# A change to a kernel

A Trainium2 kernel in raw Bass. Each change is traced through the code before it is run; then its result is given, and at the end why.

## The inputs

The reference program's inputs, by name, type and shape:

~~~text
x: float32 [8, 256, 512]
cond_2048: float32 [8, 512]
L0_cond_Wq: float32 [256, 256]
L0_cond_Wk: float32 [256, 256]
L0_cond_Wv: float32 [256, 256]
L0_cond_b: float32 [1]
L0_ffn_gate_W_packed: int32 [4096, 256]
L0_ffn_gate_scales: float32 [4096, 16]
L0_ffn_up_W_packed: int32 [4096, 256]
L0_ffn_up_scales: float32 [4096, 16]
L0_ffn_down_W_packed: int32 [512, 2048]
L0_ffn_down_scales: float32 [512, 128]
~~~

## The kernel

This version passes the check below. Parts that the changes do not touch are left out, as marked.

~~~python
from contextlib import ExitStack
import concourse.bass as bass
import numpy as np
from concourse import mybir
P = 128
B, C, T = 8, 256, 512
F = 4096
NHEAD, DH = 16, 16
CK = C // P
TT = T // P
BLOCK = 32
QUADS = NHEAD // 4
UNIT_HEADS = P // DH
SEED_ROW = 64
MAX_ROW = 96
STACK_ROWS = 98
SEED_Q = 1024.0
MASK_K = 32768.0
MAX_K = 16.0
SCORE_SCALE = DH ** -0.5
Y_SCALE = 64.0
W_SCALE = 64.0
I_SCALE = 64.0
CODE_SCALE = 2.0 ** 14
GROUPS = 4
UNITS = F // P // GROUPS
CHUNKS = B * C // 512
WORDS = 2 * P + 2 * P + 256
DQ_STEPS = 4
STACK_DMAS = 5
def build(nc, x, mask, bias, wq, wk, wv, packed, scales, out):
    f32, f16, u32 = mybir.dt.float32, mybir.dt.float16, mybir.dt.uint32
    ALU, ACT, AX = mybir.AluOpType, mybir.ActivationFunctionType, mybir.AxisListType
    ctx = ExitStack()
    with ctx:
        def sb(name, shape, dt):
            return ctx.enter_context(nc.sbuf_tensor(name, shape, dt))
        def ps(name, shape, dt):
            return ctx.enter_context(nc.psum_tensor(name, shape, dt))
        def sem(name):
            return ctx.enter_context(nc.semaphore(name))
        y_hi = sb("y_hi", [P, TT, B * C], f16)
        y_lo = sb("y_lo", [P, TT, B * C], f16)
# ... lines 44 to 48 left out
        dq_mag = sb("dq_mag", [P, WORDS], u32)
        dq_w = sb("dq_w", [P, 2, WORDS], f32)
        big = sb("big", [P, 8192], f32)
        p_exp = big[:, :].rearrange("p (a h k q) -> p a h k q", a=2, h=4, k=2)
        acc = big[:, :].rearrange("p (r h) -> p r h", h=T)
        wide = sb("wide", [P, 2 * UNITS * 2 * WORDS], f16)
        half = UNITS * 2 * WORDS
        w_odd = [wide[:, i * half:(i + 1) * half].rearrange("p (u e w) -> p u e w", u=UNITS, e=2) for i in range(2)]
        stack = NHEAD * T
        q_stack = wide[:, 0:stack].rearrange("p (h q) -> p h q", q=T)
        k_stack = wide[:, stack:2 * stack].rearrange("p (h q) -> p h q", q=T)
        v_words = TT * NHEAD * 32
        v_rows = wide[:, 2 * stack:2 * stack + 2 * v_words].bitcast(f32).rearrange(
            "p (k h d) -> p k h d", k=TT, h=NHEAD)
# ... lines 63 to 72 left out
        y_f = sb("y_f", [P, TT, 64], f32)
        y_rec = sb("y_rec", [P, TT, 4], f32)
        maxima = sb("maxima", [P, 2, 16], f32)
        max_rows = [sb("max_hi", [16, P], f16), sb("max_lo", [16, P], f16)]
# ... lines 77 to 92 left out
        seed_dram = nc.dram_tensor("seed_rows", [B, 3, T], f16, kind="Internal").ap()
        qk_dram = nc.dram_tensor("qk_parts", [2, 4, DH, UNIT_HEADS, T], f16, kind="Internal").ap()
        psum = ps("psum", [P, 8, 512], f32)
        p_score, p_max, p_av, p_misc = psum[:, 0:4, :], psum[:, 4:6, :], psum[:, 6, :], psum[:, 7, :]
# ... lines 97 to 103 left out
        setup = sem("setup")
        fixed = sem("fixed")
# ... lines 106 to 115 left out
        qk_lo = sem("qk_lo")
# ... lines 117 to 119 left out
        stack_in = [sem("stack_in0"), sem("stack_in1")]
        max_mm = sem("max_mm")
        max_red = sem("max_red")
# ... lines 123 to 125 left out
        max_in = sem("max_in")
        score_mm = sem("score_mm")
        exp_done = sem("exp_done")
        av_done = sem("av_done")
# ... lines 130 to 133 left out
        y_hi_s = sem("y_hi_s")
        y_lo_s = sem("y_lo_s")
# ... lines 136 to 154 left out
        block = ctx.enter_context(nc.Block())
        AHEAD = 10
        PLAN = (
            "A2 m A3 m AO m F1 S0a S1a V1a X d0 m m S2a V1b V1h m S3a m Y S0b MT MH XH YN m m ML S1b A0 m "
            "m A1 m S2b m S3b m Q0a m Q0b m Q0h Q0l",
            "A2 m S0a m d1 K0a K0b m ws K0h S1a m S2a m A3 K0l AO m m S3a Y m MT MH ML S0b m S1b m Q1a YN "
            "m Q1b Q1h m S2b Q1l A0 m m A1 m S3b m",
            "S0a d2 K1a m S1a m K1b K1h m S2a m F0 K1l S3a m A2 m d3 A3 MT AO m MH m S0b ML Y m S1b m V0a "
            "YN m S2b m S3b A0 m m A1 m m",
            "S0a m S1a m A2 m m V0b S2a V0h m m A3 m AO S3a m MT m S0b m Y YN MH m ML S1b m S2b A0 m S3b "
            "U m A1 m m wh",
        )
        WORK = ("Q0", "K0", "Q1", "K1", "V0", "V1")
        def plan(g, first, last):
            tile = AHEAD + sum(steps.split().count("m") for steps in PLAN[:g])
            for step in PLAN[g].split():
                if step in ("A2", "A3", "AO", "Y", "YN") and first and g == 0:
                    continue
                if step in ("MT", "MH", "ML") and last and g == QUADS - 1:
                    continue
                if last and (step in ("X", "XH", "F0") or step[0:2] in WORK and step[0:2] != "V1"):
                    continue
                if step == "m":
                    quad, at = 1 + tile // 16, tile % 16
                    tile += 1
                    if not (last and quad >= QUADS):
                        yield step, (quad, at)
                else:
                    yield step, None
        def of_batch(b, g):
            return (b, g) if g < 4 else (b + 1, g - 4)
        def batches(eng, body):
            body(0, True, False)
            with eng.Fori(1, B - 1) as b:
                body(b, False, False)
            body(B - 1, False, True)
        def wait_from(eng, sem, value):
            if not isinstance(value, int) or value > 0:
                eng.wait_ge(sem, value)
        def chunks(eng, body):
            for g in range(GROUPS):
                if g == 0:
                    body(0, 0)
                with eng.Fori(1 if g == 0 else 0, CHUNKS) as t:
                    body(g, t)
        def wait_apart(eng, spare, sem, value):
            eng.wait_ge(sem, value)
            eng.reg_mov(spare, 0)
        def unit_of(w, u):
            return w[:, u] if isinstance(u, int) else w[:, bass.ds(u, 1)].rearrange("p u e w -> p (u e) w")
        def pair(value):
            return float(np.array([value, value], np.float16).view(np.float32)[0])
        def load_x(sp, b):
            sp.dma_start(x_in, x[b].rearrange("(k p) t -> p k t", p=P)).then_inc(x_loaded, 16)
        def load_unit(sp, n, count):
            wait_from(sp, w_f_s, count)
            sp.dma_start(dq_packed[:, :], packed[n]).then_inc(dq_in, 16)
            sp.dma_start(dq_scales[:, :], scales[n].unsqueeze(1).broadcast_to([8, 16, WORDS])).then_inc(dq_in, 16)
        def store_qk(sp, b, u, side):
            sp.wait_ge(qk_lo, 4 * b + 2 * u + side + 1)
            for n in (2 * side, 2 * side + 1):
                sp.dma_start(qk_dram[u, n].rearrange("r h q -> h r q"), parts[:, u, n]).then_inc(qk_out[u], 16)
        def fill_stack(sp, b, u, first):
            sp.wait_ge(qk_out[u], 64 * b + 64)
            if not first:
                sp.wait_ge(score_mm, 32 * (b - 1) + 16 * u + 16)
            heads = slice(u * UNIT_HEADS, (u + 1) * UNIT_HEADS)
            for j in range(2):
                rows = slice(j * 2 * DH, (j + 1) * 2 * DH)
                sp.dma_start(q_stack[rows, heads, :],
                             qk_dram[u, j:j + 1].broadcast_to([2, DH, UNIT_HEADS, T])).then_inc(stack_in[u], 16)
                sp.dma_start(k_stack[rows, heads, :], qk_dram[u, 2:4]).then_inc(stack_in[u], 16)
            sp.dma_start(k_stack[SEED_ROW:SEED_ROW + 3, heads, :],
                         seed_dram[b].unsqueeze(1).broadcast_to([3, UNIT_HEADS, T])).then_inc(stack_in[u], 16)
        def move_max(sp, b, g):
            sp.wait_ge(max_lo_s, 4 * b + g + 1)
            for i in range(2):
                sp.dma_start(q_stack[MAX_ROW + i:MAX_ROW + i + 1, 4 * g:4 * g + 4, :].rearrange(
                    "o h (t q) -> o (h t) q", q=P), max_rows[i][:, :]).then_inc(max_in, 16)
        def weight_f(pool, n):
            pool.wait_ge(dq_step, DQ_STEPS * n + DQ_STEPS)
            pool.wait_ge(scaled, n + 1)
            wait_from(pool, w_lo_s, n)
            nc.gpsimd.tensor_tensor(dq_w[:, :, :], dq_code[:, :].bitcast(f16).rearrange("p (w e) -> p e w", e=2),
                                    dq_scales[:, :].unsqueeze(1).broadcast_to([P, 2, WORDS]),
                                    ALU.mult).then_inc(w_f_s, 1)
        def weight_scale(act, n):
            act.wait_ge(dq_in, 32 * n + 32)
            nc.scalar.activation(dq_scales[:, :], dq_scales[:, :], ACT.Copy,
                                 scale=CODE_SCALE * W_SCALE).then_inc(scaled, 1)
        def weight_lo(pool, n, w, u):
            wait_apart(pool, pool_spare, w_hi_s, n + 1)
            nc.gpsimd.tensor_tensor(unit_of(w[1], u), dq_w[:, :, :], unit_of(w[0], u),
                                    ALU.subtract).then_inc(w_lo_s, 1)
        def weight_hi(act, n, w, u):
            wait_apart(act, act_spare, w_f_s, n + 1)
            nc.scalar.copy(unit_of(w[0], u), dq_w[:, :, :]).then_inc(w_hi_s, 1)
# ... lines 252 to 270 left out
        def _(sp):
            load_x(sp, 0)
            for i, w in enumerate((wq, wk, wv)):
                sp.dma_start(w_proj[i], w.rearrange("(k p) o -> p k o", p=P)).then_inc(proj_in[i], 16)
            load_unit(sp, 0, 0)
            sp.wait_ge(setup, 3)
            sp.wait_ge(fixed, 2)
            sp.dma_start(seed_dram, seed).then_inc(seed_out, 16)
            store_qk(sp, 0, 0, 0)
            store_qk(sp, 0, 0, 1)
            sp.wait_ge(seed_out, 16)
            fill_stack(sp, 0, 0, True)
            move_max(sp, 0, 0)
            def body(b, first, last):
                for g in range(QUADS):
                    for step, _ in plan(g, first, last):
                        if step == "ML":
                            move_max(sp, *of_batch(b, g + 1))
                        elif step == "X":
                            sp.wait_ge(x_lo_s, b + 1)
                            if first:
                                sp.wait_ge(v_proj, 1)
                            load_x(sp, b + 1)
                        elif step[0:2] in WORK and step[0] != "V" and step[2] == "l":
                            store_qk(sp, b + 1, int(step[1]), "QK".index(step[0]))
                        elif step == "F0":
                            fill_stack(sp, b + 1, 0, False)
                        elif step == "F1":
                            fill_stack(sp, b, 1, first)
                        elif step == "U":
                            load_unit(sp, b + 1, b + 1)
            batches(sp, body)
            sp.wait_ge(av_done, 8 * B)
            for r in range(CHUNKS):
                sp.dma_start(acc[:, 4 * r:4 * r + 4, :],
                             x.rearrange("b (k p) t -> p (b k) t", p=P)[:, 4 * r:4 * r + 4, :]).then_inc(acc_in, 16)
            with sp.Fori(UNITS + 1, GROUPS * UNITS) as n:
                load_unit(sp, n, n)
            for r in range(4 * CHUNKS):
                sp.wait_ge(acc_add, 4 * (GROUPS - 1) * CHUNKS + r + 1)
                sp.dma_start(out[r * P:(r + 1) * P, :], acc[:, r, :]).then_inc(stored, 16)
            sp.wait_ge(stored, 16 * 4 * CHUNKS)
        @block.gpsimd
        def _(pool):
            nc.gpsimd.memset(k_stack[SEED_ROW:MAX_ROW, :, :].bitcast(f32), 0.0).then_inc(fixed, 1)
            pool.wait_ge(fixed, 1)
            nc.gpsimd.memset(k_stack[MAX_ROW:STACK_ROWS, :, :].bitcast(f32), pair(MAX_K)).then_inc(fixed, 1)
            pool.wait_ge(fixed, 2)
            nc.gpsimd.memset(v_rows[:, :, :, :], 0.0).then_inc(fixed, 1)
            pool.wait_ge(fixed, 3)
            nc.gpsimd.memset(v_rows[:, :, :, DH:DH + 1], 1.0 / Y_SCALE).then_inc(fixed, 1)
            pool.wait_ge(fixed, 4)
            nc.gpsimd.memset(ident[:, :], 0.0).then_inc(ident_in, 1)
            pool.wait_ge(ident_in, 1)
            nc.gpsimd.affine_select(out=ident[:, :], in_=ident[:, :], compare_op=ALU.not_equal, fill=1.0, base=0,
                                    pattern=[[-1, P]], channel_multiplier=1).then_inc(ident_in, 1)
            def split_y(b, g):
                q = 4 * b + g
                cols = bass.ds(b * C + g * 64, 64)
                wait_apart(pool, pool_spare, y_norm, q + 1)
                nc.gpsimd.tensor_copy(y_hi[:, :, cols], y_f[:, :, :]).then_inc(y_hi_s, 1)
                wait_apart(pool, pool_spare, y_hi_s, q + 1)
                nc.gpsimd.tensor_tensor(y_lo[:, :, cols], y_f[:, :, :], y_hi[:, :, cols],
                                        ALU.subtract).then_inc(y_lo_s, 1)
            def x_low(b):
                pool.wait_ge(x_hi_s, b + 1)
                nc.gpsimd.tensor_tensor(x_parts[1][:, :, :], x_in, x_parts[0][:, :, :],
                                        ALU.subtract).then_inc(x_lo_s, 1)
            x_low(0)
            def body(b, first, last):
                for g in range(QUADS):
                    for step, _ in plan(g, first, last):
                        if step == "YN":
                            split_y(*((b, g - 1) if g else (b - 1, 3)))
                        elif step == "XH":
                            x_low(b + 1)
                        elif step == "d3":
                            weight_f(pool, b)
                        elif step == "wh":
                            weight_lo(pool, b, weights[0], b)
            batches(pool, body)
            split_y(B - 1, 3)
            for g in range(GROUPS - 1):
                with pool.Fori(0, CHUNKS) as t:
                    for i in range(2):
                        weight_f(pool, (g + 1) * UNITS + 2 * t + i)
                        weight_lo(pool, (g + 1) * UNITS + 2 * t + i, weights[(g + 1) % 2], 2 * t + i)
        @block.scalar
        def _(act):
            def qk_part(b, side, u, first, bank):
                n = 4 * b + 2 * u + side
                if not first:
# ... lines 363 to 366 left out
                scale = (1.0 if first else 1.0 / W_SCALE) if side else any_now[:, :]
                nc.scalar.activation(qk[side][u][0], bank, ACT.Copy, scale=scale).then_inc(qk_hi, 1)
            def v_part(b, u, first, scale):
                act.wait_ge(v_proj, 2 * b + u + 1)
                if not first:
                    act.wait_ge(av_done, 8 * (b - 1) + 4 * u + 4)
                nc.scalar.activation(v_rows[:, :, u * UNIT_HEADS:(u + 1) * UNIT_HEADS, 0:DH],
                                     p_misc.rearrange("p (k h d) -> p k h d", k=TT, h=UNIT_HEADS),
                                     ACT.Copy, scale=scale).then_inc(v_ready, 1)
            def x_high(b):
                act.wait_ge(x_loaded, 16 * b + 16)
                wait_from(act, v_proj, 2 * b)
                nc.scalar.copy(x_parts[0][:, :, :], x_in).then_inc(x_hi_s, 1)
            def max_part(b, g, first):
                q = 4 * b + g
                act.wait_ge(max_t, q + 1)
                if not (first and g == 0):
                    act.wait_ge(max_in, 32 * q)
                nc.scalar.activation(max_rows[0][:, :], p_misc[0:16, 0:P], ACT.Copy,
                                     scale=-1.0 / MAX_K).then_inc(max_hi_s, 1)
            act.dma_start(mask_all[:, 0:T], mask[0].partition_broadcast(P)).then_inc(mask_in, 16)
            act.dma_start(mask_b, mask).then_inc(seed_in, 16)
# ... lines 389 to 392 left out
            for u in range(2):
                for side in range(2):
                    qk_part(0, side, u, True, psum[:, 2 * u + side, :])
            act.wait_ge(fixed, 4)
            v_part(0, 0, True, 1.0)
            x_high(0)
# ... lines 399 to 401 left out
            store_qk(act, 0, 1, 0)
            store_qk(act, 0, 1, 1)
            max_part(0, 0, True)
            def body(b, first, last):
                for g in range(QUADS):
                    q = 4 * b + g
                    for step, arg in plan(g, first, last):
                        if step[0] == "S":
                            h, a = int(step[1]), "ab".index(step[2])
                            act.wait_ge(score_mm, 8 * q + 4 * a + h + 1)
                            wait_from(act, av_done, 2 * q - 1 + a)
                            nc.scalar.activation(p_exp[:, a, h], p_score[:, 2 * (h % 2):2 * (h % 2) + 2, :], ACT.Exp,
                                                 scale=SCORE_SCALE).then_inc(exp_done, 1)
                        elif step == "AO":
                            copy_av(q - 1)
                        elif step == "MH":
                            max_part(*of_batch(b, g + 1), False)
                        elif step[0:2] in WORK and step[2] == "h":
                            u = int(step[1])
                            if step[0] == "V":
                                v_part(b + 1 - u, u, first and u == 1, 1.0 / W_SCALE)
                            else:
                                qk_part(b + 1, "QK".index(step[0]), u, False, p_misc)
                        elif step == "XH":
                            x_high(b + 1)
                        elif step == "ws":
                            weight_scale(act, b)
                        elif step == "wh":
                            weight_hi(act, b, weights[0], b)
            def copy_av(q):
                act.wait_ge(av_done, 2 * q + 2)
                wait_from(act, y_t, q)
                nc.scalar.copy(av_sb[:, :], p_av).then_inc(av_out, 1)
            batches(act, body)
            copy_av(4 * B - 1)
# ... lines 437 to 457 left out
            chunks(act, chunk)
        @block.vector
        def _(dve):
            nc.vector.memset(q_stack[SEED_ROW:MAX_ROW, :, :].bitcast(f32), pair(SEED_Q)).then_inc(setup, 1)
            dve.wait_ge(mask_in, 16)
            nc.vector.reduce_max(any_now[:, :], mask_all[:, 0:T], AX.X).then_inc(any_set, 1)
            dve.wait_ge(seed_in, 32)
            nc.vector.reduce_max(any_b, mask_b, AX.X).then_inc(dve_own, 1)
            nc.vector.tensor_scalar(mask_s, mask_b, 1.0, MASK_K, ALU.subtract, ALU.mult).then_inc(dve_own, 1)
            nc.vector.tensor_scalar(bias_s, bias_b, 1.0 / (SCORE_SCALE * SEED_Q), None, ALU.mult).then_inc(dve_own, 1)
            dve.wait_ge(dve_own, 3)
            nc.vector.tensor_scalar(seed[:, 0, :], mask_s, any_b, None, ALU.mult).then_inc(dve_own, 1)
            nc.vector.tensor_scalar(bias_s, bias_s, any_b, None, ALU.mult).then_inc(dve_own, 1)
            dve.wait_ge(dve_own, 5)
            nc.vector.tensor_copy(bias_hi, bias_s).then_inc(dve_own, 1)
            dve.wait_ge(dve_own, 6)
            nc.vector.tensor_tensor(bias_lo, bias_s, bias_hi, ALU.subtract).then_inc(dve_own, 1)
            nc.vector.tensor_scalar(mask_s, mask_b, 0.0, None, ALU.mult).then_inc(dve_own, 1)
            dve.wait_ge(dve_own, 8)
            nc.vector.tensor_scalar(seed[:, 1, :], mask_s, bias_hi, None, ALU.add).then_inc(setup, 1)
            nc.vector.tensor_scalar(seed[:, 2, :], mask_s, bias_lo, None, ALU.add).then_inc(setup, 1)
            def qk_part(b, side, u, bank, first):
                n = 4 * b + 2 * u + side
                dve.wait_ge(qk_hi, n + 1)
                scale = (1.0 if first else 1.0 / W_SCALE) if side else any_now[:, :]
                nc.vector.scalar_tensor_tensor(out=qk[side][u][1], in0=bank, scalar=scale, in1=qk[side][u][0],
                                               op0=ALU.mult, op1=ALU.subtract).then_inc(qk_lo, 1)
            def reduce_maximum(b, g, n):
                q = 4 * b + g
                if n == 0:
                    wait_from(dve, max_t, q - 1)
                dve.wait_ge(max_mm, 16 * q + n + 1)
                nc.vector.reduce_max(maxima[:, g % 2, n:n + 1], p_max[:, n % 2, :], AX.X).then_inc(max_red, 1)
            def max_part(b, g):
                q = 4 * b + g
                dve.wait_ge(max_hi_s, q + 1)
                nc.vector.scalar_tensor_tensor(out=max_rows[1][:, :], in0=p_misc[0:16, 0:P], scalar=-1.0 / MAX_K,
                                               in1=max_rows[0][:, :], op0=ALU.mult,
                                               op1=ALU.subtract).then_inc(max_lo_s, 1)
            def normalise(q):
                dve.wait_ge(y_t, q + 1)
                nc.vector.reciprocal(y_rec[:, :, :], y_rows[:, :, :, DH]).then_inc(y_rec_s, 1)
                dve.wait_ge(y_rec_s, q + 1)
                wait_from(dve, y_lo_s, q)
                nc.vector.tensor_tensor(y_f[:, :, :].rearrange("p k (h d) -> p k h d", h=4), y_rows[:, :, :, 0:DH],
                                        y_rec[:, :, :].unsqueeze(3).broadcast_to([P, TT, 4, DH]),
# ... lines 504 to 510 left out
            for i in range(3):
                dve.wait_ge(wp_hi_s, i + 1)
                nc.vector.scalar_tensor_tensor(out=w_parts[i][1], in0=w_proj[i], scalar=W_SCALE, in1=w_parts[i][0],
                                               op0=ALU.mult, op1=ALU.subtract).then_inc(wp_lo_s, 1)
            dve.wait_ge(dve_own, 9)
            nc.vector.tensor_scalar(any_key[:, :], any_key[:, :], 1.0 / W_SCALE, None, ALU.mult).then_inc(dve_own, 1)
            dve.wait_ge(dve_own, 10)
            for n in range(16):
                reduce_maximum(0, 0, n)
            max_part(0, 0)
            for n in range(AHEAD):
                reduce_maximum(0, 1, n)
            def body(b, first, last):
                if not last:
                    nc.vector.tensor_copy(any_now[:, :], any_key[:, bass.ds(b + 1, 1)]).then_inc(any_set, 1)
                for g in range(QUADS):
                    for step, arg in plan(g, first, last):
                        if step == "m":
                            reduce_maximum(*of_batch(b, arg[0]), arg[1])
                        elif step == "ML":
                            max_part(*of_batch(b, g + 1))
                        elif step == "YN":
                            normalise(4 * b + g - 1)
                        elif step[0:2] in WORK and step[2] == "l":
                            qk_part(b + 1, "QK".index(step[0]), int(step[1]), p_misc, False)
                        elif step[0] == "d":
                            decode(dve, b, int(step[1]))
# ... lines 538 to 566 left out
        def _(pe):
# ... lines 568 to 572 left out
            def first_v():
                for t in range(TT):
                    for k in range(CK):
                        last = nc.tensor.matmul(p_misc[:, t * P:(t + 1) * P], x_in[:, k, t * P:(t + 1) * P],
                                                w_proj[2][:, k, 0:P], start=(k == 0), stop=(k == CK - 1))
                last.then_inc(v_proj, 1)
            def project_qk(side, u, k):
                for n, (i, j) in enumerate(((0, 0), (0, 1), (1, 0))):
                    last = nc.tensor.matmul(p_misc, w_parts[side][i][:, k, u * P:(u + 1) * P], x_parts[j][:, k, :],
                                            start=(k == 0 and n == 0), stop=(k == CK - 1 and n == 2))
                if k == CK - 1:
                    last.then_inc(qk_proj, 1)
            def project_v(u, i):
                for t in (2 * i, 2 * i + 1):
                    for k in range(CK):
                        for n, (a, c) in enumerate(((0, 0), (0, 1), (1, 0))):
                            last = nc.tensor.matmul(p_misc[:, t * P:(t + 1) * P], x_parts[a][:, k, t * P:(t + 1) * P],
                                                    w_parts[2][c][:, k, u * P:(u + 1) * P],
                                                    start=(k == 0 and n == 0), stop=(k == CK - 1 and n == 2))
                if i == 1:
                    last.then_inc(v_proj, 1)
            def max_tile(b, g, n):
                if n == 0:
                    pe.wait_ge(stack_in[g // 2], 16 * STACK_DMAS * b + 16 * STACK_DMAS)
                wait_from(pe, max_red, 16 * (4 * b + g) + n - 1)
                h, t = 4 * g + n // 4, n % 4
                nc.tensor.matmul(p_max[:, n % 2, :], q_stack[0:MAX_ROW, h, t * P:(t + 1) * P],
                                 k_stack[0:MAX_ROW, h, :], start=True, stop=True).then_inc(max_mm, 1)
            def transpose_maxima(b, g):
                pe.wait_ge(max_red, 16 * (4 * b + g) + 16)
                nc.tensor.transpose(p_misc[0:16, 0:P], maxima[:, g % 2, :], ident[:, :]).then_inc(max_t, 1)
            def scores(b, g, h, a):
                n = 8 * (4 * b + g) + 4 * a + h
                if h == 0 and a == 0:
                    pe.wait_ge(max_in, 32 * (4 * b + g) + 32)
                wait_from(pe, exp_done, n - 1)
                for j in range(2):
                    k = 2 * a + j
                    last = nc.tensor.matmul(p_score[:, 2 * (h % 2) + j, :],
                                            k_stack[0:STACK_ROWS, 4 * g + h, k * P:(k + 1) * P],
                                            q_stack[0:STACK_ROWS, 4 * g + h, :], start=True, stop=True)
                last.then_inc(score_mm, 1)
            def product_v(b, g, k):
                q, a, j = 4 * b + g, k // 2, k % 2
                if j == 0:
                    pe.wait_ge(exp_done, 8 * q + 4 * a + 4)
                if k == 0:
                    pe.wait_ge(v_ready, 2 * b + g // 2 + 1)
                    wait_from(pe, y_norm, q)
                for h in range(4):
                    last = nc.tensor.matmul(p_av[32 * h:32 * h + 32, :], v_rows[:, k, 4 * g + h, :],
                                            p_exp[:, a, h, j, :], start=(k == 0), stop=(k == TT - 1))
                if j == 1:
                    last.then_inc(av_done, 1)
            def transpose_y(q):
                pe.wait_ge(av_out, q + 1)
                for t in range(TT):
                    last = nc.tensor.transpose(p_av[:, t * P:(t + 1) * P], av_sb[:, t * P:(t + 1) * P], ident[:, :])
                last.then_inc(y_t, 1)
            pe.wait_ge(x_loaded, 16)
            for u in range(2):
                for side in range(2):
                    pe.wait_ge(proj_in[side], 16)
                    first_qk(side, u, psum[:, 2 * u + side, :])
            pe.wait_ge(proj_in[2], 16)
            first_v()
            for n in range(16):
                max_tile(0, 0, n)
            pe.wait_ge(v_ready, 1)
            pe.wait_ge(ident_in, 2)
            transpose_maxima(0, 0)
            for n in range(AHEAD):
                max_tile(0, 1, n)
            def three_products(dst, w, cols, i, t, tiles=range(TT)):
                rows = bass.ds(t * 512, 512)
                for k in tiles:
                    c = slice(cols + k // 2 * P, cols + k // 2 * P + P)
                    nc.tensor.matmul(dst, w[0][:, i, k % 2, c], y_hi[:, k, rows], start=(k == 0), stop=False)
                    nc.tensor.matmul(dst, w[0][:, i, k % 2, c], y_lo[:, k, rows], start=False, stop=False)
                    last = nc.tensor.matmul(dst, w[1][:, i, k % 2, c], y_hi[:, k, rows], start=False,
                                            stop=(k == TT - 1))
                return last
            def first_gate_up(n):
                if n == 0:
                    pe.wait_ge(max_red, 16 * 4 * B)
                    pe.wait_ge(y_lo_s, 8)
                    pe.wait_ge(w_lo_s, 1)
                dst = (p_gate, p_up)[n // TT][0]
                done = three_products(dst, weights[0], 2 * P * (n // TT), 0, 0, (n % TT,))
                if n % TT == TT - 1:
                    done.then_inc((gate_mm, up_mm)[n // TT], 1)
            def body(b, first, last):
                misc = (max_lo_s, 4 * b + 1)
                for g in range(QUADS):
                    q = 4 * b + g
                    for step, arg in plan(g, first, last):
                        if step[0] == "S":
                            scores(b, g, int(step[1]), "ab".index(step[2]))
                            if last and g == QUADS - 1:
                                first_gate_up(4 * "ab".index(step[2]) + int(step[1]))
                        elif step == "m":
                            max_tile(*of_batch(b, arg[0]), arg[1])
                        elif step in ("A2", "A3"):
                            product_v(*((b, g - 1) if g else (b - 1, 3)), int(step[1]))
                        elif step in ("A0", "A1"):
                            product_v(b, g, int(step[1]))
                        elif step == "Y":
                            transpose_y(q - 1)
                        elif step == "MT":
                            pe.wait_ge(*misc)
                            transpose_maxima(*of_batch(b, g + 1))
                            misc = (max_lo_s, q + 2)
                        elif step[0:2] in WORK and step[2] in "ab":
                            u, piece = int(step[1]), "ab".index(step[2])
                            if piece == 0:
                                pe.wait_ge(*misc)
                            if step == "V1a":
                                pe.wait_ge(wp_lo_s, 3)
                                pe.wait_ge(x_lo_s, b + 1)
                            if step == "Q0a":
                                pe.wait_ge(x_lo_s, b + 2)
                            if step[0] == "V":
                                project_v(u, piece)
                                misc = (v_ready, 2 * (b + 1 - u) + u + 1)
                            else:
                                side = "QK".index(step[0])
                                project_qk(side, u, piece)
                                misc = (qk_lo, 4 * (b + 1) + 2 * u + side + 1)
            batches(pe, body)
            product_v(B - 1, 3, 2)
            product_v(B - 1, 3, 3)
# ... lines 704 to 747 left out
def by_parity(a, axis):
    shape = a.shape
    a = a.reshape(*shape[:axis], shape[axis] // 256, 128, 2, *shape[axis + 1:])
    return a.swapaxes(axis + 1, axis + 2).reshape(shape)
def kernel(**inputs):
# ... lines 753 to 776 left out
    args = {k: nc.dram_tensor(k, v.shape, mybir.dt.from_np(v.dtype), kind="ExternalInput").ap()
            for k, v in arrays.items()}
    out = nc.dram_tensor("out", (B * C, T), mybir.dt.float32, kind="ExternalOutput").ap()
# ... lines 780 to 784 left out
~~~

## The check

Each version is built for the chip and then run in the instruction-level simulator with its race detector on. The run must end, and the outputs must be finite and agree with the reference within bounds. A version can fail by a data race, a semaphore race, a deadlock, NaN or inf, wrong values, a read of memory that it has not written, or a refusal by the build. The simulator fills memory that was never written with NaN and refuses most reads of bytes that still belong to an earlier tile.

## Change 1, to the kernel above

~~~diff
--- before.py
+++ after.py
@@ -11,9 +11,11 @@
 BLOCK = 32
 QUADS = NHEAD // 4
 UNIT_HEADS = P // DH
-SEED_ROW = 64
-MAX_ROW = 96
-STACK_ROWS = 98
+HALF = 64
+SLOTS = NHEAD // 2
+SEED_ROW = 48
+MAX_ROW = 51
+STACK_ROWS = 53
 SEED_Q = 1024.0
 MASK_K = 32768.0
 MAX_K = 16.0
@@ -27,7 +29,8 @@
 CHUNKS = B * C // 512
 WORDS = 2 * P + 2 * P + 256
 DQ_STEPS = 4
-STACK_DMAS = 5
+STACK_DMAS = 10
+MAX_DMAS = 4
 def build(nc, x, mask, bias, wq, wk, wv, packed, scales, out):
     f32, f16, u32 = mybir.dt.float32, mybir.dt.float16, mybir.dt.uint32
     ALU, ACT, AX = mybir.AluOpType, mybir.ActivationFunctionType, mybir.AxisListType
@@ -49,14 +52,14 @@
         dq_mag = sb("dq_mag", [P, WORDS], u32)
         dq_w = sb("dq_w", [P, 2, WORDS], f32)
         big = sb("big", [P, 8192], f32)
-        p_exp = big[:, :].rearrange("p (a h k q) -> p a h k q", a=2, h=4, k=2)
+        p_exp = big[:, :].rearrange("p (k e i q) -> p k e i q", k=TT, e=2, i=2)
         acc = big[:, :].rearrange("p (r h) -> p r h", h=T)
         wide = sb("wide", [P, 2 * UNITS * 2 * WORDS], f16)
         half = UNITS * 2 * WORDS
         w_odd = [wide[:, i * half:(i + 1) * half].rearrange("p (u e w) -> p u e w", u=UNITS, e=2) for i in range(2)]
         stack = NHEAD * T
-        q_stack = wide[:, 0:stack].rearrange("p (h q) -> p h q", q=T)
-        k_stack = wide[:, stack:2 * stack].rearrange("p (h q) -> p h q", q=T)
+        q_stack = wide[:, 0:stack].rearrange("p (b s q) -> p b s q", b=2, q=T)
+        k_stack = wide[:, stack:2 * stack].rearrange("p (b s q) -> p b s q", b=2, q=T)
         v_words = TT * NHEAD * 32
         v_rows = wide[:, 2 * stack:2 * stack + 2 * v_words].bitcast(f32).rearrange(
             "p (k h d) -> p k h d", k=TT, h=NHEAD)
@@ -155,14 +158,14 @@
         block = ctx.enter_context(nc.Block())
         AHEAD = 10
         PLAN = (
-            "A2 m A3 m AO m F1 S0a S1a V1a X d0 m m S2a V1b V1h m S3a m Y S0b MT MH XH YN m m ML S1b A0 m "
-            "m A1 m S2b m S3b m Q0a m Q0b m Q0h Q0l",
-            "A2 m S0a m d1 K0a K0b m ws K0h S1a m S2a m A3 K0l AO m m S3a Y m MT MH ML S0b m S1b m Q1a YN "
-            "m Q1b Q1h m S2b Q1l A0 m m A1 m S3b m",
-            "S0a d2 K1a m S1a m K1b K1h m S2a m F0 K1l S3a m A2 m d3 A3 MT AO m MH m S0b ML Y m S1b m V0a "
-            "YN m S2b m S3b A0 m m A1 m m",
-            "S0a m S1a m A2 m m V0b S2a V0h m m A3 m AO S3a m MT m S0b m Y YN MH m ML S1b m S2b A0 m S3b "
-            "U m A1 m m wh",
+            "X F1 A2 m S00 m A3 m S01 AO m V1a m S10 m V1b V1h S11 m Y d0 m MT S20 m MH YN m ML S21 m m XH A0 S30 m "
+            "Q0a m Q0b Q0h m S31 m Q0l A1 m m",
+            "A2 m S00 m A3 m S01 AO m d1 K0a m S10 m K0b K0h ws S11 m Y m K0l MT S20 m MH YN m ML S21 m Q1a m A0 S30 m "
+            "Q1b Q1h m F0 m S31 m Q1l A1 m m",
+            "A2 m S00 m A3 m S01 AO m d2 K1a m S10 m K1b K1h S11 m Y m K1l MT S20 m MH YN m ML S21 m d3 m A0 S30 m "
+            "V0a m m S31 m A1 m m",
+            "A2 m S00 m A3 m S01 AO m V0b V0h m S10 m S11 m Y m MT S20 m MH YN m ML G1 S21 m U m A0 S30 m "
+            "m m S31 m A1 m wh m",
         )
         WORK = ("Q0", "K0", "Q1", "K1", "V0", "V1")
         def plan(g, first, last):
@@ -172,7 +175,9 @@
                     continue
                 if step in ("MT", "MH", "ML") and last and g == QUADS - 1:
                     continue
-                if last and (step in ("X", "XH", "F0") or step[0:2] in WORK and step[0:2] != "V1"):
+                if step == "F1" and not first:
+                    continue
+                if last and (step in ("X", "XH", "F0", "G1") or step[0:2] in WORK and step[0:2] != "V1"):
                     continue
                 if step == "m":
                     quad, at = 1 + tile // 16, tile % 16
@@ -183,11 +188,13 @@
                     yield step, None
         def of_batch(b, g):
             return (b, g) if g < 4 else (b + 1, g - 4)
+        def of_side(side, g):
+            return side if g < 4 else 1 - side
+        def head_of(g, e, i):
+            return 8 * (g // 2) + 4 * e + 2 * (g % 2) + i
         def batches(eng, body):
-            body(0, True, False)
-            with eng.Fori(1, B - 1) as b:
-                body(b, False, False)
-            body(B - 1, False, True)
+            for b in range(B):
+                body(b, b % 2, b == 0, b == B - 1)
         def wait_from(eng, sem, value):
             if not isinstance(value, int) or value > 0:
                 eng.wait_ge(sem, value)
@@ -214,23 +221,27 @@
             sp.wait_ge(qk_lo, 4 * b + 2 * u + side + 1)
             for n in (2 * side, 2 * side + 1):
                 sp.dma_start(qk_dram[u, n].rearrange("r h q -> h r q"), parts[:, u, n]).then_inc(qk_out[u], 16)
-        def fill_stack(sp, b, u, first):
+        def fill_stack(sp, b, side, u, again):
             sp.wait_ge(qk_out[u], 64 * b + 64)
-            if not first:
-                sp.wait_ge(score_mm, 32 * (b - 1) + 16 * u + 16)
-            heads = slice(u * UNIT_HEADS, (u + 1) * UNIT_HEADS)
-            for j in range(2):
-                rows = slice(j * 2 * DH, (j + 1) * 2 * DH)
-                sp.dma_start(q_stack[rows, heads, :],
-                             qk_dram[u, j:j + 1].broadcast_to([2, DH, UNIT_HEADS, T])).then_inc(stack_in[u], 16)
-                sp.dma_start(k_stack[rows, heads, :], qk_dram[u, 2:4]).then_inc(stack_in[u], 16)
-            sp.dma_start(k_stack[SEED_ROW:SEED_ROW + 3, heads, :],
-                         seed_dram[b].unsqueeze(1).broadcast_to([3, UNIT_HEADS, T])).then_inc(stack_in[u], 16)
-        def move_max(sp, b, g):
+            if again:
+                sp.wait_ge(score_mm, 32 * (b - 2) + 16 * u + 16)
+            slots = slice(4 * u, 4 * u + 4)
+            for e in range(2):
+                r, heads = HALF * e, slice(4 * e, 4 * e + 4)
+                sp.dma_start(q_stack[r:r + 32, side, slots, :],
+                             qk_dram[u, 0:1, :, heads].broadcast_to([2, DH, 4, T])).then_inc(stack_in[u], 16)
+                sp.dma_start(q_stack[r + 32:r + 48, side, slots, :], qk_dram[u, 1, :, heads]).then_inc(stack_in[u], 16)
+                sp.dma_start(k_stack[r:r + 32, side, slots, :], qk_dram[u, 2:4, :, heads]).then_inc(stack_in[u], 16)
+                sp.dma_start(k_stack[r + 32:r + 48, side, slots, :], qk_dram[u, 2, :, heads]).then_inc(stack_in[u], 16)
+                sp.dma_start(k_stack[r + SEED_ROW:r + SEED_ROW + 3, side, slots, :],
+                             seed_dram[b].unsqueeze(1).broadcast_to([3, 4, T])).then_inc(stack_in[u], 16)
+        def move_max(sp, b, side, g):
             sp.wait_ge(max_lo_s, 4 * b + g + 1)
-            for i in range(2):
-                sp.dma_start(q_stack[MAX_ROW + i:MAX_ROW + i + 1, 4 * g:4 * g + 4, :].rearrange(
-                    "o h (t q) -> o (h t) q", q=P), max_rows[i][:, :]).then_inc(max_in, 16)
+            for e in range(2):
+                for i in range(2):
+                    r = HALF * e + MAX_ROW + i
+                    sp.dma_start(q_stack[r:r + 1, side, 2 * g:2 * g + 2, :].rearrange(
+                        "o h (t q) -> o (h t) q", q=P), max_rows[i][8 * e:8 * e + 8, :]).then_inc(max_in, 16)
         def weight_f(pool, n):
             pool.wait_ge(dq_step, DQ_STEPS * n + DQ_STEPS)
             pool.wait_ge(scaled, n + 1)
@@ -273,19 +284,20 @@
             for i, w in enumerate((wq, wk, wv)):
                 sp.dma_start(w_proj[i], w.rearrange("(k p) o -> p k o", p=P)).then_inc(proj_in[i], 16)
             load_unit(sp, 0, 0)
-            sp.wait_ge(setup, 3)
+            sp.wait_ge(setup, 4)
             sp.wait_ge(fixed, 2)
             sp.dma_start(seed_dram, seed).then_inc(seed_out, 16)
             store_qk(sp, 0, 0, 0)
             store_qk(sp, 0, 0, 1)
             sp.wait_ge(seed_out, 16)
-            fill_stack(sp, 0, 0, True)
-            move_max(sp, 0, 0)
-            def body(b, first, last):
+            fill_stack(sp, 0, 0, 0, False)
+            move_max(sp, 0, 0, 0)
+            def body(b, side, first, last):
                 for g in range(QUADS):
                     for step, _ in plan(g, first, last):
                         if step == "ML":
-                            move_max(sp, *of_batch(b, g + 1))
+                            nb, ng = of_batch(b, g + 1)
+                            move_max(sp, nb, of_side(side, g + 1), ng)
                         elif step == "X":
                             sp.wait_ge(x_lo_s, b + 1)
                             if first:
@@ -294,13 +306,15 @@
                         elif step[0:2] in WORK and step[0] != "V" and step[2] == "l":
                             store_qk(sp, b + 1, int(step[1]), "QK".index(step[0]))
                         elif step == "F0":
-                            fill_stack(sp, b + 1, 0, False)
+                            fill_stack(sp, b + 1, 1 - side, 0, not first)
                         elif step == "F1":
-                            fill_stack(sp, b, 1, first)
+                            fill_stack(sp, b, side, 1, False)
+                        elif step == "G1":
+                            fill_stack(sp, b + 1, 1 - side, 1, not first)
                         elif step == "U":
                             load_unit(sp, b + 1, b + 1)
             batches(sp, body)
-            sp.wait_ge(av_done, 8 * B)
+            sp.wait_ge(av_done, 16 * B)
             for r in range(CHUNKS):
                 sp.dma_start(acc[:, 4 * r:4 * r + 4, :],
                              x.rearrange("b (k p) t -> p (b k) t", p=P)[:, 4 * r:4 * r + 4, :]).then_inc(acc_in, 16)
@@ -312,10 +326,9 @@
             sp.wait_ge(stored, 16 * 4 * CHUNKS)
         @block.gpsimd
         def _(pool):
-            nc.gpsimd.memset(k_stack[SEED_ROW:MAX_ROW, :, :].bitcast(f32), 0.0).then_inc(fixed, 1)
-            pool.wait_ge(fixed, 1)
-            nc.gpsimd.memset(k_stack[MAX_ROW:STACK_ROWS, :, :].bitcast(f32), pair(MAX_K)).then_inc(fixed, 1)
-            pool.wait_ge(fixed, 2)
+            for e in range(2):
+                nc.gpsimd.memset(k_stack[HALF * e + 32:HALF * e + 64].bitcast(f32), pair(MAX_K)).then_inc(fixed, 1)
+                pool.wait_ge(fixed, e + 1)
             nc.gpsimd.memset(v_rows[:, :, :, :], 0.0).then_inc(fixed, 1)
             pool.wait_ge(fixed, 3)
             nc.gpsimd.memset(v_rows[:, :, :, DH:DH + 1], 1.0 / Y_SCALE).then_inc(fixed, 1)
@@ -326,18 +339,19 @@
                                     pattern=[[-1, P]], channel_multiplier=1).then_inc(ident_in, 1)
             def split_y(b, g):
                 q = 4 * b + g
-                cols = bass.ds(b * C + g * 64, 64)
+                hi, lo = (y[:, :, bass.ds(b * C + (g // 2) * P, P)].rearrange(
+                    "p t (e l c) -> p t e l c", e=2, l=2)[:, :, :, g % 2, :] for y in (y_hi, y_lo))
+                f = y_f[:, :, :].rearrange("p t (e c) -> p t e c", e=2)
                 wait_apart(pool, pool_spare, y_norm, q + 1)
-                nc.gpsimd.tensor_copy(y_hi[:, :, cols], y_f[:, :, :]).then_inc(y_hi_s, 1)
+                nc.gpsimd.tensor_copy(hi, f).then_inc(y_hi_s, 1)
                 wait_apart(pool, pool_spare, y_hi_s, q + 1)
-                nc.gpsimd.tensor_tensor(y_lo[:, :, cols], y_f[:, :, :], y_hi[:, :, cols],
-                                        ALU.subtract).then_inc(y_lo_s, 1)
+                nc.gpsimd.tensor_tensor(lo, f, hi, ALU.subtract).then_inc(y_lo_s, 1)
             def x_low(b):
                 pool.wait_ge(x_hi_s, b + 1)
                 nc.gpsimd.tensor_tensor(x_parts[1][:, :, :], x_in, x_parts[0][:, :, :],
                                         ALU.subtract).then_inc(x_lo_s, 1)
             x_low(0)
-            def body(b, first, last):
+            def body(b, side, first, last):
                 for g in range(QUADS):
                     for step, _ in plan(g, first, last):
                         if step == "YN":
@@ -369,7 +383,7 @@
             def v_part(b, u, first, scale):
                 act.wait_ge(v_proj, 2 * b + u + 1)
                 if not first:
-                    act.wait_ge(av_done, 8 * (b - 1) + 4 * u + 4)
+                    act.wait_ge(av_done, 16 * (b - 1) + 8 * u + 8)
                 nc.scalar.activation(v_rows[:, :, u * UNIT_HEADS:(u + 1) * UNIT_HEADS, 0:DH],
                                      p_misc.rearrange("p (k h d) -> p k h d", k=TT, h=UNIT_HEADS),
                                      ACT.Copy, scale=scale).then_inc(v_ready, 1)
@@ -381,7 +395,7 @@
                 q = 4 * b + g
                 act.wait_ge(max_t, q + 1)
                 if not (first and g == 0):
-                    act.wait_ge(max_in, 32 * q)
+                    act.wait_ge(max_in, 16 * MAX_DMAS * q)
                 nc.scalar.activation(max_rows[0][:, :], p_misc[0:16, 0:P], ACT.Copy,
                                      scale=-1.0 / MAX_K).then_inc(max_hi_s, 1)
             act.dma_start(mask_all[:, 0:T], mask[0].partition_broadcast(P)).then_inc(mask_in, 16)
@@ -402,15 +416,15 @@
             store_qk(act, 0, 1, 0)
             store_qk(act, 0, 1, 1)
             max_part(0, 0, True)
-            def body(b, first, last):
+            def body(b, side, first, last):
                 for g in range(QUADS):
                     q = 4 * b + g
                     for step, arg in plan(g, first, last):
                         if step[0] == "S":
-                            h, a = int(step[1]), "ab".index(step[2])
-                            act.wait_ge(score_mm, 8 * q + 4 * a + h + 1)
-                            wait_from(act, av_done, 2 * q - 1 + a)
-                            nc.scalar.activation(p_exp[:, a, h], p_score[:, 2 * (h % 2):2 * (h % 2) + 2, :], ACT.Exp,
+                            k, i = int(step[1]), int(step[2])
+                            act.wait_ge(score_mm, 8 * q + 2 * k + i + 1)
+                            wait_from(act, av_done, 4 * q - 3 + k)
+                            nc.scalar.activation(p_exp[:, k, :, i], p_score[:, 2 * i:2 * i + 2, :], ACT.Exp,
                                                  scale=SCORE_SCALE).then_inc(exp_done, 1)
                         elif step == "AO":
                             copy_av(q - 1)
@@ -429,7 +443,7 @@
                         elif step == "wh":
                             weight_hi(act, b, weights[0], b)
             def copy_av(q):
-                act.wait_ge(av_done, 2 * q + 2)
+                act.wait_ge(av_done, 4 * q + 4)
                 wait_from(act, y_t, q)
                 nc.scalar.copy(av_sb[:, :], p_av).then_inc(av_out, 1)
             batches(act, body)
@@ -458,7 +472,8 @@
             chunks(act, chunk)
         @block.vector
         def _(dve):
-            nc.vector.memset(q_stack[SEED_ROW:MAX_ROW, :, :].bitcast(f32), pair(SEED_Q)).then_inc(setup, 1)
+            for e in range(2):
+                nc.vector.memset(q_stack[HALF * e + 32:HALF * e + 64].bitcast(f32), pair(SEED_Q)).then_inc(setup, 1)
             dve.wait_ge(mask_in, 16)
             nc.vector.reduce_max(any_now[:, :], mask_all[:, 0:T], AX.X).then_inc(any_set, 1)
             dve.wait_ge(seed_in, 32)
@@ -520,7 +535,7 @@
             max_part(0, 0)
             for n in range(AHEAD):
                 reduce_maximum(0, 1, n)
-            def body(b, first, last):
+            def body(b, side, first, last):
                 if not last:
                     nc.vector.tensor_copy(any_now[:, :], any_key[:, bass.ds(b + 1, 1)]).then_inc(any_set, 1)
                 for g in range(QUADS):
@@ -591,39 +606,39 @@
                                                     start=(k == 0 and n == 0), stop=(k == CK - 1 and n == 2))
                 if i == 1:
                     last.then_inc(v_proj, 1)
-            def max_tile(b, g, n):
+            def max_tile(b, side, g, n):
                 if n == 0:
                     pe.wait_ge(stack_in[g // 2], 16 * STACK_DMAS * b + 16 * STACK_DMAS)
                 wait_from(pe, max_red, 16 * (4 * b + g) + n - 1)
-                h, t = 4 * g + n // 4, n % 4
-                nc.tensor.matmul(p_max[:, n % 2, :], q_stack[0:MAX_ROW, h, t * P:(t + 1) * P],
-                                 k_stack[0:MAX_ROW, h, :], start=True, stop=True).then_inc(max_mm, 1)
+                e, i, t = n // 8, n // 4 % 2, n % 4
+                rows, s = slice(HALF * e, HALF * e + MAX_ROW), 2 * g + i
+                nc.tensor.matmul(p_max[:, n % 2, :], q_stack[rows, side, s, t * P:(t + 1) * P],
+                                 k_stack[rows, side, s, :], start=True, stop=True).then_inc(max_mm, 1)
             def transpose_maxima(b, g):
                 pe.wait_ge(max_red, 16 * (4 * b + g) + 16)
                 nc.tensor.transpose(p_misc[0:16, 0:P], maxima[:, g % 2, :], ident[:, :]).then_inc(max_t, 1)
-            def scores(b, g, h, a):
-                n = 8 * (4 * b + g) + 4 * a + h
-                if h == 0 and a == 0:
-                    pe.wait_ge(max_in, 32 * (4 * b + g) + 32)
+            def scores(b, side, g, k, i):
+                n = 8 * (4 * b + g) + 2 * k + i
+                if k == 0 and i == 0:
+                    pe.wait_ge(max_in, 16 * MAX_DMAS * (4 * b + g) + 16 * MAX_DMAS)
                 wait_from(pe, exp_done, n - 1)
-                for j in range(2):
-                    k = 2 * a + j
-                    last = nc.tensor.matmul(p_score[:, 2 * (h % 2) + j, :],
-                                            k_stack[0:STACK_ROWS, 4 * g + h, k * P:(k + 1) * P],
-                                            q_stack[0:STACK_ROWS, 4 * g + h, :], start=True, stop=True)
+                for e in range(2):
+                    rows, s = slice(HALF * e, HALF * e + STACK_ROWS), 2 * g + i
+                    last = nc.tensor.matmul(p_score[:, 2 * i + e, :], k_stack[rows, side, s, k * P:(k + 1) * P],
+                                            q_stack[rows, side, s, :], start=True, stop=True)
                 last.then_inc(score_mm, 1)
             def product_v(b, g, k):
-                q, a, j = 4 * b + g, k // 2, k % 2
-                if j == 0:
-                    pe.wait_ge(exp_done, 8 * q + 4 * a + 4)
+                q = 4 * b + g
+                pe.wait_ge(exp_done, 8 * q + 2 * k + 2)
                 if k == 0:
                     pe.wait_ge(v_ready, 2 * b + g // 2 + 1)
                     wait_from(pe, y_norm, q)
-                for h in range(4):
-                    last = nc.tensor.matmul(p_av[32 * h:32 * h + 32, :], v_rows[:, k, 4 * g + h, :],
-                                            p_exp[:, a, h, j, :], start=(k == 0), stop=(k == TT - 1))
-                if j == 1:
-                    last.then_inc(av_done, 1)
+                for e in range(2):
+                    for i in range(2):
+                        r = 64 * e + 32 * i
+                        last = nc.tensor.matmul(p_av[r:r + 32, :], v_rows[:, k, head_of(g, e, i), :],
+                                                p_exp[:, k, e, i, :], start=(k == 0), stop=(k == TT - 1))
+                last.then_inc(av_done, 1)
             def transpose_y(q):
                 pe.wait_ge(av_out, q + 1)
                 for t in range(TT):
@@ -637,12 +652,12 @@
             pe.wait_ge(proj_in[2], 16)
             first_v()
             for n in range(16):
-                max_tile(0, 0, n)
+                max_tile(0, 0, 0, n)
             pe.wait_ge(v_ready, 1)
             pe.wait_ge(ident_in, 2)
             transpose_maxima(0, 0)
             for n in range(AHEAD):
-                max_tile(0, 1, n)
+                max_tile(0, 0, 1, n)
             def three_products(dst, w, cols, i, t, tiles=range(TT)):
                 rows = bass.ds(t * 512, 512)
                 for k in tiles:
@@ -661,17 +676,18 @@
                 done = three_products(dst, weights[0], 2 * P * (n // TT), 0, 0, (n % TT,))
                 if n % TT == TT - 1:
                     done.then_inc((gate_mm, up_mm)[n // TT], 1)
-            def body(b, first, last):
+            def body(b, side, first, last):
                 misc = (max_lo_s, 4 * b + 1)
                 for g in range(QUADS):
                     q = 4 * b + g
                     for step, arg in plan(g, first, last):
                         if step[0] == "S":
-                            scores(b, g, int(step[1]), "ab".index(step[2]))
+                            scores(b, side, g, int(step[1]), int(step[2]))
                             if last and g == QUADS - 1:
-                                first_gate_up(4 * "ab".index(step[2]) + int(step[1]))
+                                first_gate_up(2 * int(step[1]) + int(step[2]))
                         elif step == "m":
-                            max_tile(*of_batch(b, arg[0]), arg[1])
+                            nb, ng = of_batch(b, arg[0])
+                            max_tile(nb, of_side(side, arg[0]), ng, arg[1])
                         elif step in ("A2", "A3"):
                             product_v(*((b, g - 1) if g else (b - 1, 3)), int(step[1]))
                         elif step in ("A0", "A1"):
@@ -695,9 +711,9 @@
                                 project_v(u, piece)
                                 misc = (v_ready, 2 * (b + 1 - u) + u + 1)
                             else:
-                                side = "QK".index(step[0])
-                                project_qk(side, u, piece)
-                                misc = (qk_lo, 4 * (b + 1) + 2 * u + side + 1)
+                                part = "QK".index(step[0])
+                                project_qk(part, u, piece)
+                                misc = (qk_lo, 4 * (b + 1) + 2 * u + part + 1)
             batches(pe, body)
             product_v(B - 1, 3, 2)
             product_v(B - 1, 3, 3)
~~~

### Trace

1. The diff, hunk by hunk.
 - Constants: `SEED_ROW` 48, `MAX_ROW` 51, `STACK_ROWS` 53, `STACK_DMAS` 10, `MAX_DMAS` 4.
 - Views: `p_exp` is reshaped to (k e i q); `q_stack` and `k_stack` become [P, 2 sides, 8 slots, 512].
 - `PLAN`: all four strings are rewritten, with new steps `S{k}{i}` and `G1`; `F1` runs only on the first batch.
 - Helpers: `of_side` and `head_of` are new; `batches` unrolls in Python.
 - SP: `fill_stack`, `move_max`, and the waits on `setup`, `score_mm` and `av_done`.
 - Pool: the memsets, and the column order in `split_y`.
 - ACT: waits on `av_done` and `max_in`, and the Exp slices.
 - DVE: two memsets and the body signature.
 - PE: `max_tile`, `scores`, `product_v`, and the body.

2. Stack size and initial bytes. 2 x 8 x 512 = 8192 elements, equal to `stack`, so there is no growth. The memsets cover partitions 32..63 and 96..127. The fill then overwrites 32..47 in Q, and 32..47 plus 48..50 in K. Q rows 48..50 keep `SEED_Q` and K rows 51..52 keep `MAX_K`; `max_rows` fills Q rows 51..52. `scores` reads 53 rows and `max_tile` reads 51, all written. `setup` now totals 2 + 2 = 4, matching `sp.wait_ge(setup, 4)`. `fixed` reaches 1, 2, 3, 4, as before.

3. Does `fill_stack` carry the right data? Rows 0..31 give q_hi·k_hi and q_hi·k_lo; rows 32..47 give q_lo·k_hi. Only lo·lo is dropped, and it is tiny. Slot 2g+i in half e holds unit head 4e + 2(g%2) + i, which is `head_of`. Five DMAs for each of two halves is 10 = `STACK_DMAS`. The sides of every copy hold equal counts: [32,4,512] against [2,16,4,512]. This closes.

4. Refill order. `score_mm` rises 8 per quad. For b-2 and unit u the last quad ends at 32(b-2)+16u+16, the value waited for. Rewriting `qk_dram[1]` for b+1 follows Q1a on PE, after `max_tile(b, .., 2, 0)` waited on `stack_in[1]`. Ordered.

5. Row tiles at partitions 0 and 64. The Trainium skill's PSUM page says that writes from different row tiles must not meet in one bank. `scores` writes bank 2i+e, so each bank sees one half. In `max_tile`, n=8 (half 1) follows n=6 (half 0) in bank 4; n=8 waits `max_red` ≥ 16q+7, so reduction 6 has finished. That holds provided the counters match the tile numbers.

6. Do they? `plan` starts each quad at `AHEAD + sum(... count("m") ...)` and every `m` advances `tile` by one, uncapped. For a batch to hand over to the next, 64 tiles must be issued: 10..73. Old strings: 16 in each quad, total 64. New string g=0: A2 m1, S00 m2, A3 m3, AO m4, V1a m5, S10 m6, S11 m7, d0 m8, S20 m9, YN m10, S21 m11 m12, S30 m13, Q0a m14, Q0h m15, S31 m16, A1 m17 m18. That is 18, not 16.

7. The other strings. g=1: eight before `MT`, then S20 m9, YN m10, S21 m11, Q1a m12, S30 m13, Q1h m14, F0 m15, S31 m16, A1 m17 m18. g=2: eight, then S20, YN, S21, d3, S30 reach 13, `V0a m m` 15, S31 16, `A1 m m` 18. g=3: eight, then S20, YN, S21, U, S30 reach 13, `m m` 15, S31 16, `A1 m` 17, `wh m` 18. The batch total is 72.

8. What is issued with b=0? Tiles 10..81. Quad 5, tiles 64..79, is all of (1, 1); tiles 80 and 81 are quad 6, that is (1, 2, n=0) and (1, 2, n=1). The next body starts at tile 10 again, which is (1, 1, n=10). So eight tiles repeat: (1,1,10..15) and (1,2,0..1). No guard removes them: the only skip is `last and quad >= QUADS`.

9. Could body 0 hang first on tile 80? It needs `stack_in[1]` ≥ 320. `G1` precedes it in g=3, with `qk_out[1]` ≥ 128 supplied by Q1l and K1l, and `again` is false on the first batch. It completes. The transposes in g=0..3 come after tiles 18, 36, 54, 72, past the required 16, 32, 48, 64, so no maxima are missing there.

10. Counters at the boundary. Prologue 16 + 10, body 0 adds 72: 98 matmuls, `max_mm` reaches 98, and `max_red` reaches 98 when DVE catches up. The last two tiles used banks 4 (n=0) and 5 (n=1).

11. First `m` of body 1: `max_tile(1, 1, 1, 10)` writes `p_max[:, 0]` (bank 4) and waits `max_red` ≥ 16·5 + 9 = 89. The last reader of bank 4 is reduction 97, of (1,2,0). A count of 89 does not cover it. Is another wait in between enough? `A2` before it waits `exp_done`, which comes from ACT; DVE's reduction 97 is not in that chain. So the PE write is unordered with the DVE read.

12. The reader side is plainer. DVE's `reduce_maximum(1, 1, 10)` waits `max_mm` ≥ 16·5 + 11 = 91. `max_mm` already counts 98 before the repeated matmul is issued, so this wait can pass on old increments, and DVE may read bank 4 while or before PE writes it. PE and DVE on one bank and quadrant at once is also a collision on the PSUM page. The surplus grows by 8 for each further batch, so it never heals.

13. Remaining places. `move_max` issues four DMAs, 64 per quad, matching both `max_in` waits. Exp of k waits `av_done` ≥ 4q-3+k, which is `product_v(q-1, k)`. `y_f` column (e, i, d) goes to e·64 + (g%2)·32 + i·16 + d, which agrees with `head_of`. `av_done` totals 16B. Misc bank hand-offs (V1h, K0l, K1l and V0h before `MT`) run in plan order. Lines in qk_part, decode, chunk and others are left out; nothing here rests on them.

14. Weighing. Layout, mapping, refills and DMA counts hold. The plan issues 72 maximum tiles per batch, while `max_mm` and `max_red` thresholds assume 64. From the second batch the waits at steps 11 and 12 are satisfied by surplus increments, leaving the `p_max` accesses of PE and DVE unordered on any schedule. Wrong maxima would only come later. The forecast is a data race on PSUM.

Verdict before the run: it fails with a data race (chance of passing: 4 in 100).

### Result

The version failed with a data race.

~~~text
PsumBankConflict: PSUM bank conflict (core 0): PE WRITE(psum) and the earlier PE WRITE(psum) both use PSUM bank 4, partitions 0-31, and nothing orders them: the earlier instruction is PE instruction #322 and engine PE is only synchronized with PE instructions through #317. PSUM collision: two Tensor Engine matmuls from different row tiles (stationary operands at SBUF partitions 0 and 64, tiling mode 64x128) write the same PSUM bank quadrant (partitions 0-127 and 0-127) without ordering. The PE array runs different row tiles of one tiling mode concurrently; on trn2 this is NRT error 1004 (PSUM_COLLISION) at 4 or more fp32 columns per matmul and silently wrong sums at 1-2 columns.
Prior Instruction I-5587 :  PE Matmult wait:S[max_red]>=95 out=[dt.float32@psum_set+2048:[[4096, 128], [1, 512]]] in=[dt.float16@wide_set+14336:[[24576, 51], [1, 512]], dt.float16@wide_set+6144:[[24576, 51], [1, 128]]] start_tensor_calc=True stop_tensor_calc=True tile_size=(64, 128) tile_position=(0, 0)  update:S[max_mm]++1
Current Instruction I-5596 :  PE Matmult wait:S[max_red]>=89 out=[dt.float32@psum_set+2048:[[4096, 128], [1, 512]]] in=[dt.float16@wide_set+1586176:[[24576, 51], [1, 512]], dt.float16@wide_set+1578240:[[24576, 51], [1, 128]]] start_tensor_calc=True stop_tensor_calc=True tile_size=(64, 128) tile_position=(64, 0)  update:S[max_mm]++1
~~~

## Trying a fix

Steps 6 to 12 found it: 72 `m` steps per batch instead of 64. The message's pair is tile (1,2,0), `max_red` >= 95, then repeated tile (1,1,10), >= 89, both in PSUM bank 4 from row tiles 0 and 64. Each `PLAN` string must issue 16.

~~~diff
--- before.py
+++ after.py
@@ -160,11 +160,11 @@
         PLAN = (
             "X F1 A2 m S00 m A3 m S01 AO m V1a m S10 m V1b V1h S11 m Y d0 m MT S20 m MH YN m ML S21 m m XH A0 S30 m "
-            "Q0a m Q0b Q0h m S31 m Q0l A1 m m",
+            "Q0a m Q0b Q0h m S31 m Q0l A1",
             "A2 m S00 m A3 m S01 AO m d1 K0a m S10 m K0b K0h ws S11 m Y m K0l MT S20 m MH YN m ML S21 m Q1a m A0 S30 m "
-            "Q1b Q1h m F0 m S31 m Q1l A1 m m",
+            "Q1b Q1h m F0 m S31 m Q1l A1",
             "A2 m S00 m A3 m S01 AO m d2 K1a m S10 m K1b K1h S11 m Y m K1l MT S20 m MH YN m ML S21 m d3 m A0 S30 m "
-            "V0a m m S31 m A1 m m",
+            "V0a m m S31 m A1",
             "A2 m S00 m A3 m S01 AO m V0b V0h m S10 m S11 m Y m MT S20 m MH YN m ML G1 S21 m U m A0 S30 m "
-            "m m S31 m A1 m wh m",
+            "m m S31 m A1 wh",
         )
         WORK = ("Q0", "K0", "Q1", "K1", "V0", "V1")
~~~

Tiles 10 to 73 are issued per batch, so the next body resumes exactly where the last stopped and the thresholds match again. Eight `m` steps still precede each `MT`, and six are needed. The total is 26 + 7 * 64 + 38 = 512, which `first_gate_up` awaits. The risk is a second fault in later batches, in side refills or in left-out tail lines, that the early stop hid; the printed waits show none. Chance of passing: 84 in 100.

The patched version passed the check.

The run confirms that 16 `m` steps per string let the changed kernel pass; the patched version was not run on a chip. This cures the fault and gives up only the surplus tiles; other `m` steps could go, with six left before each `MT`. "Tiles 10 to 73 are issued per batch" fails for the last batch, which stops at 47. "Each `PLAN` string must issue 16" is too strict: `plan` counts on across the strings, so the thresholds need 64 per full batch, with the 16 tiles of a quad issued before its `MT`. No run tested one string alone.

## Why change 1 failed

The rule, in the message and on the Trainium skill's PSUM page: two TensorE writes from different row tiles of one tiling mode must not meet in one bank and quadrant unordered. The page's measured result is error 1004 at 4 or more fp32 columns per matmul; these write 512. Before the change, the strings held 16 `m` each, and the operands of `max_tile` and `scores` all started at partition 0.

The trace in hindsight. The forecast of a data race was right, and steps 6 to 8 decided it; the recount agrees. Step 12's "already counts 98 before the repeated matmul is issued" is not guaranteed: the waits in the code guarantee only 96, through (1,2,1) waiting `max_red` ≥ 96. That still passes 91. Step 12's "grows by 8 for each further batch" does not hold for the last batch, where the guard `last and quad >= QUADS` stops at tile 47 and 38 tiles are issued with either set of strings. Step 14 names "`p_max` accesses of PE and DVE" as the fault; the pair reported first is two PE writes, which step 5's row-tile condition already described. The PE-against-DVE overlap of steps 11 and 12 is not in the message; the patched version lacks it, since its thresholds match the tile count. The pass fits the closings on layout, refills and DMA counts.

To carry over. When a step schedule held in strings is rewritten, count the steps that advance a tile counter per string and per loop body, and compare the totals with the constants in the semaphore thresholds. Where matmuls use row tiles at partitions 0 and 64, a stale threshold can also let two PE writes collide in one bank.
